# A change to a kernel

A Trainium2 kernel in raw Bass. Each change is traced through the code before it is run; then its result is given, and at the end why.

## The inputs

From the reference program:

~~~python
kernel_name = 'mk_cond_resid_d2_seqx_r4_2a4fdc'
~~~

The reference program's inputs, by name, type and shape:

~~~text
x: float32 [2, 1024, 256]
itok_B_0_2: int32 [2]
itok_B_0_15: int32 [2]
L0_cond_expert_wi: float32 [4, 256, 1024]
L0_cond_expert_wo: float32 [4, 1024, 256]
L0_cond_share_wi: float32 [3, 256, 1024]
L0_cond_share_wo: float32 [3, 1024, 256]
L0_cond_gate_vecs: float32 [3, 4]
L0_cond_gate_w1: float32 [1024, 256]
L0_cond_gate_w2: float32 [256, 4]
L1_cond_fc1_w: float32 [1024, 256]
L1_cond_fc1_b: float32 [1024]
L1_cond_fc2_w: float32 [192, 1024]
L1_cond_fc2_b: float32 [192]
L1_cond_experts_w: float32 [16, 64, 1024]
L1_cond_experts_b: float32 [16, 64]
~~~

## The kernel

This version passes the check below. Parts that the changes do not touch are left out, as marked.

~~~python
import concourse.bass as bass
from concourse import mybir
from contextlib import ExitStack
def residual_moe_program(nc, x, itok_gate, itok_part, expert_wi, expert_wo, share_wi, share_wo, gate_vecs,
                         gate_w1, gate_w2, fc1_w, fc1_b, fc2_w, fc2_b, experts_w, experts_b, out):
    f32 = mybir.dt.float32
    f32r = mybir.dt.float32r
    i32 = mybir.dt.int32
    ALU = mybir.AluOpType
    ACT = mybir.ActivationFunctionType
    AX = mybir.AxisListType
    P = 128
    B, S, D = x.shape
    F = share_wi.shape[2]
    SHARED = fc2_w.shape[0]
    NSH = share_wi.shape[0]
    NE = expert_wi.shape[0]
    NPART = experts_w.shape[0]
    T = 512
    TB = S // T
    DK = D // P
    NF = F // P
    J = NF // 2
    SHARPNESS = 10.0
    REST = SHARED - P
    Q = 32
    NQ = P // Q
    DJ, SJ = D // Q, SHARED // Q
    PASSES = [(0, 0, "share", 0), (0, 1, "share", 0), (1, 0, "share", 1), (1, 1, "share", 1),
              (2, 0, "first", None), (3, 0, "second", None), (4, 0, "share", 2), (4, 1, "share", 2),
              (5, 1, "first", None), (6, 1, "second", None), (7, 0, "last", None), (7, 1, "last", None)]
    NP = len(PASSES)
    NS = J * NP
    FIRST_PASS = [0, 2, 4, 5, 6, 8, 9, 10]
    NSETS = len(FIRST_PASS)
# ... lines 36 to 38 left out
    ROWS_PASS = L1_PASS + 1
    W_A11, W_A22, W_A12, W_S1, W_S2, W_S3, W_S4 = range(7)
    X_B11, X_B21, X_B22, X_T1, X_T2, X_T3, X_T4 = range(7)
    PRODUCTS = {"P1": (W_A11, X_B11, 0, True, False), "P2": (W_A12, X_B21, 0, False, True),
# ... lines 43 to 45 left out
    ORDER = ["P1", "P6", "P2", "P7", "P5", "P4", "P3"]
    BLOCK = {"11": (1, 0), "12": (1, 1), "21": (0, 0), "22": (0, 1)}
    USED = ["11", "21", "22", "12"]
    SUMS = ["U2", "U3", "22", "21", "12"]
    RING = 5
    X_BATCH = [0, 1, 0, 1]
    X_MADE = [[X_T1, X_T2, X_T3, X_T4], [X_B11, X_B21, X_B22, X_T2, X_T1, X_T3, X_T4],
              [X_B11, X_B21, X_T1, X_B22, X_T2, X_T3, X_T4], [X_B11, X_T1, X_B22, X_T2, X_T3, X_B21, X_T4]]
    LOW_DVE = [[X_T1, X_T2, X_T3, X_T4], [X_B11, X_B21, X_B22, X_T2, X_T1], [X_T3, X_T4], [X_T2, X_T3, X_B21]]
    LOW_POOL = [[], [X_T3, X_T4], [X_B11, X_B21, X_T1, X_B22, X_T2],
                [X_B11, X_T1, X_B22, X_T4]]
    X_STEP = [1, J, L1_STEP, L1_STEP + J]
    POOL_LOW = L1_STEP + 1
    def made_of(s):
        return ["11", "22", "21", "12"] if s else USED
    def up_count(s, name):
        return 4 + len(ORDER) * (s - 1) + ORDER.index(name) + 1 if s else 1 + USED.index(name)
    def sum_count(s, name):
        return len(SUMS) * (s - 1) + SUMS.index(name) + 1
    def made_count(s, blk):
        return 4 * s + made_of(s).index(blk) + 1
    def low_count(s, blk):
        return made_count(s, blk) - max(0, s - POOL_LOW)
    def used_count(s, blk):
        return 4 * s + USED.index(blk) + 1
    def ring(s, blk):
        return (made_count(s, blk) - 1) % RING
    def set_count(m, j):
        return J * m + 1 + (j if m else [1, 2, 3, 0].index(j))
    def dn_count(m, j):
        return J * m + j + 1
    ctx = ExitStack()
    with ctx:
        def sb(name, shape, dt=f32):
            return ctx.enter_context(nc.sbuf_tensor(name, shape, dt))
        def sem(name):
            return ctx.enter_context(nc.semaphore(name))
# ... lines 83 to 86 left out
        wd_hi = sb("wd_hi", [P, NF, D], f32r)
        wd_lo = sb("wd_lo", [P, NF, D], f32r)
# ... lines 89 to 91 left out
        hid_hi = sb("hid_hi", [P, RING, T], f32r)
        hid_lo = sb("hid_lo", [P, RING, T], f32r)
# ... lines 94 to 99 left out
        mix = sb("mix", [P, B * TB, DK, T])
# ... lines 101 to 104 left out
        ident = sb("ident", [P, P])
# ... lines 106 to 126 left out
        held = nc.dram_tensor("held_share", [NSH, B, TB, P, DK * T], f32, kind="Internal").ap()
        held_x = nc.dram_tensor("held_x", [B, TB * DK, P, T], f32, kind="Internal").ap()
        held_up = nc.dram_tensor("held_up", [J, P, 4 * P], f32, kind="Internal").ap()
        held_dn = nc.dram_tensor("held_dn", [J, P, 2 * D], f32, kind="Internal").ap()
        held_rows = nc.dram_tensor("held_rows", [P, NF * (D - SHARED)], f32, kind="Internal").ap()
        nat_x = mix[:, :, :, :].rearrange("p t k n -> p t (k n)").rearrange("p t (j d) -> p t j d", d=D)
        nat_y = stage_up[:, :, :, :].rearrange("p j s c -> p j (s c)").rearrange("p t (j d) -> p t j d", d=D)
        rows_v = stage_dn[:, 0:2, :].rearrange("p f d -> p (f d)").rearrange("p (f c) -> p f c", f=NF)
        def half(j, i):
            return stage_up[:, j, 4 * i:4 * i + 4, :].rearrange("p s c -> p (s c)")
        MIX_ORDER = [[0, 1, 2, 3], [0, 2, 3, 1]]
        one = [back[:, i, :] for i in range(4)]
        two = [spill[:, i, :] for i in range(4)]
        MIX_HOME = [[one, one, two, one],
                    [two, [half(0, 0), half(0, 1), half(1, 0), half(1, 1)], one,
                     [half(2, 0), half(2, 1), half(3, 0), half(3, 1)]]]
        T_HOME = [one, one, [x_raw[:, :]] + one[:3], two]
        def x_home(q):
            if q == 1:
                return tuple(spill[:, i, :] for i in range(4))
            return tuple(mix[:, TB * X_BATCH[q] + t, k, :] for t in range(TB) for k in range(DK))
        def x_of(q, op):
            b11, b21, _, b22 = x_home(q)
            t1, t2, t3, t4 = T_HOME[q]
            return {X_B11: b11, X_B21: b21, X_B22: b22, X_T1: t1, X_T2: t2, X_T3: t3, X_T4: t4}[op]
        def mixed(q, block):
            return 4 * (q - 2) + MIX_ORDER[q - 2].index(block) + 1
        def bank(name):
            return ctx.enter_context(nc.psum_tensor(name, [P, T], f32))
        up_ps = [bank(f"up_ps{i}") for i in range(3)]
        out_ps = [[bank(f"out_ps{t}{k}") for k in range(DK)] for t in range(TB)]
        aux_ps = bank("aux_ps")
        x_loaded = [sem(f"x_loaded{t}") for t in range(2 * TB)]
        x_blocks = [sem(f"x_blocks{t}") for t in range(TB)]
        up_loaded = [sem(f"up_loaded{j}") for j in range(J)]
        dn_loaded = [sem(f"dn_loaded{j}") for j in range(J)]
        raw_in = [sem(f"raw_in{i}") for i in range(2)]
        turned = sem("turned")
        turned_out = [sem(f"turned_out{i}") for i in range(2)]
# ... lines 166 to 170 left out
        out_stored = sem("out_stored")
# ... lines 172 to 194 left out
        rows_ready = sem("rows_ready")
        up_done = sem("up_done")
        p1_saved = sem("p1_saved")
        sum_done = sem("sum_done")
        gelu_done = sem("gelu_done")
        hi_done = sem("hi_done")
        hid_ready = sem("hid_ready")
        hid_pool = sem("hid_pool")
# ... lines 203 to 213 left out
        third_done = sem("third_done")
        part_done = sem("part_done")
        mix_part = sem("mix_part")
        mix_step = sem("mix_step")
        y_turned = sem("y_turned")
        y_rows = sem("y_rows")
        GATE_STEPS = 5
        GATE_TERMS = (1 + NSH) * DK
        GATE_PASSES = [[0, 2, 5, 6], [1, 3, 7, 9]]
        UP_SPLIT = {J * (FIRST_PASS[m] - 1) + 1 + j: (m, j) for m in range(1, NSETS) for j in range(J)}
        DN_SPLIT = {J * (FIRST_PASS[m] - 1) + 2 + j: (m, j) for m in range(1, NSETS) for j in range(J)}
        UP_SPLIT.update({0: (0, 2), 1: (0, 3), 2: (0, 0)})
        DN_SPLIT.update({j - 1: (0, j) for j in range(1, J)})
        ROWS_SPLIT = {J * L1_PASS + 2 + j: j for j in range(J)}
        RAW_AT = [8, 11, 14, 17, 20]
        TURN_AT = [10, 13, 16, 19, 21]
        KEEP_AT = [11, 14, 17, 20, 22]
        MIX = {29: 0, 31: 1, 33: 2, 35: 3}
        block = ctx.enter_context(nc.Block())
        def evacuated(t, p):
            return p + 1
        @block.sync
        def _(sp):
            def load_pair(j, wi, wo):
                cols = slice(2 * j * P, (2 * j + 2) * P)
                for k in range(DK):
                    sp.dma_start(stage_up[:, j, 2 * k:2 * k + 2, :],
                                 wi[k * P:(k + 1) * P, cols].rearrange("p (f c) -> p f c", c=P))\
                        .then_inc(up_loaded[j], 16)
            def load_pair_down(j, wi, wo):
                cols = slice(2 * j * P, (2 * j + 2) * P)
                sp.dma_start(stage_dn[:, 2 * j:2 * j + 2, :], wo[cols, :].rearrange("(f p) d -> p f d", p=P))\
                    .then_inc(dn_loaded[j], 16)
# ... lines 247 to 254 left out
            def load_x(t):
                src = x[1, t * T:(t + 1) * T, :].rearrange("(j i) (k q c) -> i j k q c", i=Q, k=DK, q=NQ)
                for k in range(DK):
                    for q in range(NQ):
                        dst = mix[q * Q:(q + 1) * Q, TB + t, k, :].rearrange("i (j c) -> i j c", c=Q)
                        sp.dma_start(dst, src[:, :, k, q, :]).then_inc(x_blocks[t], 16)
# ... lines 261 to 271 left out
            with nc.allow_non_contiguous_dma(reason="biases, one element a partition"):
                sp.dma_start(b1[:, :], fc1_b.rearrange("(f p) -> p f", p=P)).then_inc(bias_loaded, 16)
                for b in range(B):
                    row = gate_vecs[bass.ds(t_idx[b], 1), :].rearrange("a c -> (a c)")
                    sp.dma_start(gv[:, b, 0:4], row.partition_broadcast(P)).then_inc(gv_loaded, 16)
                    sp.dma_start(gv[:, b, 4:6], gv_flat[bass.ds(t_idx[b] * (NE + 1), 2)].partition_broadcast(P))\
                        .then_inc(gv_loaded, 16)
                    sp.dma_start(b2[:, b, 0:1], col(fc2_b[0:P])).then_inc(bias_loaded, 16)
                    sp.dma_start(b2[0:REST, b, 1:2], col(fc2_b[P:SHARED])).then_inc(bias_loaded, 16)
                    sp.dma_start(b2[REST:P, b, 1:2], experts_b[bass.ds(e_idx[b], 1), :].rearrange("a p -> p a"))\
                        .then_inc(bias_loaded, 16)
            def expert(e, b):
                at = bass.ds(t_idx[b] + e, 1)
                return (expert_wi[at, :, :].rearrange("a d f -> (a d) f"),
                        expert_wo[at, :, :].rearrange("a f d -> (a f) d"))
            def source(m):
                p = FIRST_PASS[m]
                _, b, kind, i = PASSES[p]
                if kind == "share":
                    return share_wi[i], share_wo[i]
                return expert(["first", "second"].index(kind), b)
# ... lines 293 to 318 left out
            def keep_turned(j):
                sp.wait_ge(turned, 2 * j + (2 if j < J else 1))
                if j < J:
                    sp.dma_start(held_up[j], back[:, 2, :]).then_inc(turned_out[0], 16)
                    sp.dma_start(held_dn[j], back[:, 3, :]).then_inc(turned_out[1], 16)
                else:
                    sp.dma_start(held_rows, back[:, 3, :]).then_inc(turned_out[1], 16)
            def load_turned(j):
                sp.wait_ge(turned_out[0], 16 * J)
                for k in range(DK):
                    sp.dma_start(half(j, 0)[:, k * 2 * P:(k + 1) * 2 * P], held_up[j, :, k * 2 * P:(k + 1) * 2 * P])\
                        .then_inc(up_loaded[j], 16)
            def load_turned_down(j):
                sp.wait_ge(turned_out[1], 16 * (J + 1))
                sp.dma_start(stage_dn[:, 2 * j:2 * j + 2, :], held_dn[j].rearrange("p (f d) -> p f d", f=2))\
                    .then_inc(dn_loaded[j], 16)
            def load_rows():
                sp.wait_ge(wd_ready, dn_count(L1_SET, 0))
                sp.dma_start(rows_v, held_rows.rearrange("p (f c) -> p f c", f=NF)).then_inc(rows_in, 16)
            def keep_x(b):
                if b:
                    sp.wait_ge(x_back, 4)
                    sp.dma_start(held_x[1].rearrange("n p t -> p n t"), spill[:, :, :]).then_inc(x_out[1], 16)
                else:
                    sp.wait_ge(x_kept, 3)
                    for i, src in enumerate([back[:, 0, :], back[:, 1, :], x_raw[:, :], back[:, 2, :]]):
                        sp.dma_start(held_x[0, i], src).then_inc(x_out[0], 16)
            def load_back(b, o):
# ... lines 347 to 363 left out
                elif o == 2:
                    sp.wait_ge(x_ready_pool[2], len(LOW_POOL[2]))
                    sp.wait_ge(x_ready[2], len(LOW_DVE[2]))
                else:
                    sp.wait_ge(wu_ready, set_count(L1_SET, 3))
                for i in [2, 3, 0, 1]:
                    src = held[i, b, t, :, k * T:(k + 1) * T] if i < NSH else held_x[b, block]
                    sp.dma_start(MIX_HOME[b][o][i], src).then_inc(held_in[4 * b + o], 16)
            def hold(p, t):
                _, b, _, i = PASSES[p]
                sp.wait_ge(out_taken[t], evacuated(t, p))
                sp.dma_start(held[i, b, t], spill[:, DK * t:DK * (t + 1), :].rearrange("p k n -> p (k n)"))\
                    .then_inc(held_out[t], 16)
            def store(b, n):
                t, k = divmod(n, DK)
                cols = slice(k * P, (k + 1) * P)
                out_rows = out.rearrange("b (n p) d -> p (b n) d", p=P)
                tile = TB * b + t
                sp.wait_ge(y_rows, 4 * b + n + 1)
                sp.dma_start(out_rows[:, 4 * tile:4 * tile + 4, cols], nat_y[:, tile, :, cols])\
                    .then_inc(out_stored, 16)
            for it in range(NS):
                p, j = divmod(it, J)
                if j == 0 and p and PASSES[p - 1][2] == "share":
                    hold(p - 1, 1)
                if it == 1:
# ... lines 390 to 429 left out
                if it == 41:
                    load_back(1, 3)
                if j == J - 1 and PASSES[p][2] == "share":
                    hold(p, 0)
                if it in (46, 47):
                    for n in range(2):
                        store(0, 2 * (it - 46) + n)
            for n in range(4):
                store(1, n)
            sp.wait_ge(out_stored, 16 * 4 * B)
        @block.gpsimd
        def _(pool):
            def weight_sums(m, j):
                a21, a11, a22, a12, s1, s2, s3, s4 = (stage_up[:, j, i, :] for i in range(8))
                before = 4 * (set_count(m, j) - 1)
                pool.wait_ge(up_loaded[j], 32 * (m + 1))
                pool.tensor_tensor(s1, a21, a22, ALU.add).then_inc(w_sums, 1)
                pool.tensor_tensor(s3, a11, a21, ALU.subtract).then_inc(w_sums, 1)
                pool.wait_ge(w_sums, before + 1)
                pool.tensor_tensor(s2, s1, a11, ALU.subtract).then_inc(w_sums, 1)
                pool.wait_ge(w_sums, before + 3)
                pool.tensor_tensor(s4, a12, s2, ALU.subtract).then_inc(w_sums, 1)
            def up_low(m, j):
                pool.wait_ge(wu_hi_done, set_count(m, j))
                pool.tensor_tensor(wu_lo[:, j, :, :], stage_up[:, j, 1:8, :], wu_hi[:, j, :, :].bitcast(f32),
                                   ALU.subtract).then_inc(wu_ready, 1)
            def down_low(m, j):
                fs = slice(2 * j, 2 * j + 2)
                pool.wait_ge(wd_hi_done, dn_count(m, j))
                pool.tensor_tensor(wd_lo[:, fs, :], stage_dn[:, fs, :], wd_hi[:, fs, :].bitcast(f32),
                                   ALU.subtract).then_inc(wd_ready, 1)
            def rows_low(j):
                fs = slice(2 * j, 2 * j + 2)
                pool.wait_ge(rows_hi_done, j + 1)
                pool.tensor_tensor(wd_lo[:, fs, SHARED:D], rows_v[:, fs, :], wd_hi[:, fs, SHARED:D].bitcast(f32),
                                   ALU.subtract).then_inc(rows_ready, 1)
            def x_sum(q, op):
                b11, b21, b12, b22 = x_home(q)
# ... lines 468 to 484 left out
            def x_low(q, op):
                pool.wait_ge(xhi_done[q], X_MADE[q].index(op) + 1)
                pool.tensor_tensor(x_lo[:, X_BATCH[q], op, :], x_of(q, op), x_hi[:, X_BATCH[q], op, :].bitcast(f32),
                                   ALU.subtract).then_inc(x_ready_pool[q], 1)
            def x_as_whole():
                pool.wait_ge(x_ready_pool[1], len(LOW_POOL[1]))
                pool.wait_ge(x_ready[1], len(LOW_DVE[1]))
                for n, op in enumerate([X_B11, X_B21, X_B22]):
                    pool.tensor_tensor(back[:, n, :], x_hi[:, 0, op, :].bitcast(f32), x_lo[:, 0, op, :].bitcast(f32),
                                       ALU.add).then_inc(x_kept, 1)
            def mixture(b, o):
                _, _, third, whole = MIX_HOME[b][o]
                pool.wait_ge(third_done, 4 * b + o + (0 if b else 1))
                pool.tensor_tensor(third, third, whole, ALU.add).then_inc(part_done, 1)
            def last_low(s):
                n = ring(s, "12")
                pool.wait_ge(hi_done, made_count(s, "12"))
                pool.tensor_tensor(hid_lo[:, n, :], c12[:, :], hid_hi[:, n, :].bitcast(f32), ALU.subtract)\
                    .then_inc(hid_pool, 1)
# ... lines 504 to 565 left out
        def _(pe):
            def product(ps, hi_w, lo_w, hi_m, lo_m, start, stop):
                pe.matmul(ps, hi_w, hi_m, start=start, stop=False, skip_group_check=True)
                pe.matmul(ps, hi_w, lo_m, start=False, stop=False, skip_group_check=True)
                return pe.matmul(ps, lo_w, hi_m, start=False, stop=stop, skip_group_check=True)
            def wait_x(q, op):
                if op in LOW_DVE[q]:
                    pe.wait_ge(x_ready[q], LOW_DVE[q].index(op) + 1)
                elif op in LOW_POOL[q]:
                    pe.wait_ge(x_ready_pool[q], LOW_POOL[q].index(op) + 1)
            def first(blk):
                c, t = BLOCK[blk]
                ps = [up_ps[0], up_ps[1], up_ps[2], aux_ps][USED.index(blk)]
                for k in range(DK):
# ... lines 580 to 587 left out
                    mm = product(ps[:, :], wu_hi[:, J - 1, w, :], wu_lo[:, J - 1, w, :], x_hi[:, b, op, :],
                                 x_lo[:, b, op, :], k == 0, k == DK - 1)
                mm.then_inc(up_done, 1)
            def up(s, name):
                if s >= NS:
                    return
                p, j = divmod(s, J)
                m, b, _, _ = PASSES[p]
                w, op, n, start, stop = PRODUCTS[name]
                if name == "P1":
                    if p == FIRST_PASS[m] or p == 1 and j == 0:
                        pe.wait_ge(wu_ready, set_count(m, j))
                    pe.wait_ge(hid_ready, low_count(s - 1, "11"))
                if name == "P6":
                    if s == 1:
                        pe.wait_ge(hid_ready, low_count(0, "21"))
                    else:
                        pe.wait_ge(sum_done, sum_count(s - 1, "21"))
                if name == "P5":
                    if s == 1:
                        pe.wait_ge(hid_ready, low_count(0, "22"))
                    else:
                        pe.wait_ge(sum_done, sum_count(s - 1, "12"))
                if name == "P2":
                    pe.wait_ge(p1_saved, s)
                if name == "P7":
                    pe.wait_ge(sum_done, sum_count(s, "U2"))
                if name == "P4":
                    pe.wait_ge(sum_done, sum_count(s, "U3"))
                if name == "P3":
                    pe.wait_ge(sum_done, sum_count(s, "22"))
                if s in X_STEP:
                    wait_x(X_STEP.index(s), op)
                product(up_ps[n][:, :], wu_hi[:, j, w, :], wu_lo[:, j, w, :], x_hi[:, b, op, :], x_lo[:, b, op, :],
                        start, stop).then_inc(up_done, 1)
            def down(s, blk, k):
                if s < 0:
                    return
                p, j = divmod(s, J)
                m = PASSES[p][0]
                c, t = BLOCK[blk]
                f = 2 * j + c
                if k == 0:
                    if blk == "11":
                        if p == FIRST_PASS[m]:
                            pe.wait_ge(wd_ready, dn_count(m, j))
                        if p == ROWS_PASS:
                            pe.wait_ge(rows_ready, j + 1)
                    if blk == "12" and s >= POOL_LOW:
                        pe.wait_ge(hid_pool, s - POOL_LOW + 1)
                    else:
                        pe.wait_ge(hid_ready, low_count(s, blk))
                    if j == 0 and p and blk in ("11", "22"):
                        pe.wait_ge(out_taken[t], evacuated(t, p - 1))
                if s == 0:
                    pe.wait_ge(t_made[0], 4 if (blk, k) == ("11", 1) else 3)
                cols = slice(k * P, (k + 1) * P)
                n = ring(s, blk)
                start = j == 0 and blk in ("11", "22")
                stop = j == J - 1 and blk in ("21", "12")
                mm = product(out_ps[t][k][:, :], wd_hi[:, f, cols], wd_lo[:, f, cols], hid_hi[:, n, :],
                             hid_lo[:, n, :], start, stop)
                if k == DK - 1:
                    mm.then_inc(down_done, 1)
            def last_operands(it):
                down(it, "11", 0)
                down(it, "11", 1)
                up(it + 1, "P1")
                down(it, "21", 0)
                down(it, "21", 1)
                up(it + 1, "P6")
                down(it, "22", 0)
                up(it + 1, "P2")
                down(it, "22", 1)
                up(it + 1, "P7")
                up(it + 1, "P5")
                down(it, "12", 0)
                up(it + 1, "P4")
                down(it, "12", 1)
                up(it + 1, "P3")
            def turn_x(t, k):
                for j in range(T // P):
                    if k == 0 and j % 2 == 0:
                        pe.wait_ge(x_loaded[2 * t + j // 2], 16)
                    mm = pe.transpose(out_ps[t][k][:, j * P:(j + 1) * P], nat_x[:, t, j, k * P:(k + 1) * P],
                                      ident[:, :])
                mm.then_inc(x_turned, 1)
            def turn_y(b, n):
                t, k = divmod(n, DK)
                pe.wait_ge(out_taken[t], evacuated(t, L1_PASS + b))
                if b or n:
                    pe.wait_ge(y_rows, 4 * b + n)
                else:
                    pe.wait_ge(gate_exp_done, B)
                for j in range(T // P):
                    cols = slice(j * P, (j + 1) * P)
                    mm = pe.transpose(aux_ps[:, cols], mix[:, TB * b + t, k, cols], ident[:, :])
                mm.then_inc(y_turned, 1)
            def gate_first(b):
                pe.wait_ge(gate_sums[b], GATE_TERMS)
                if b:
                    pe.wait_ge(gate_exp_done, b)
                for half in range(DK):
                    mm = pe.matmul(aux_ps[:, half * P:(half + 1) * P], gate_part[:, b, half * P:(half + 1) * P],
                                   ones[:, :], start=True, stop=True)
                mm.then_inc(gate_up, 1)
            def gate_second(b):
                if b == 0:
                    pe.wait_ge(gw_loaded, 32)
                pe.wait_ge(gate_hid_done, b + 1)
                for half in range(DK):
                    mm = pe.matmul(aux_ps[:, 0:4], gate_hid[:, half, :], gw2[:, half, :],
                                   start=(half == 0), stop=(half == DK - 1))
                mm.then_inc(gate_logits, 1)
            def warm(n):
                for _ in range(n):
                    pe.matmul(up_ps[2][:, 0:P], zeros[:, :], zeros[:, :], start=True, stop=True)
# ... lines 705 to 714 left out
            first("22")
            first("12")
            for it in range(NS):
                if it == X_STEP[3] - 1:
                    last_operands(it)
                    continue
                up(it + 1, "P1")
                if it == 40:
                    gate_second(1)
                down(it, "11", 0)
                up(it + 1, "P6")
                down(it, "11", 1)
                up(it + 1, "P2")
# ... lines 728 to 744 left out
                    gate_first(1)
                if it == 45:
                    turn_y(0, 1)
                if it == 46:
                    turn_y(0, 3)
                down(it, "12", 0)
                if it == NS - 1:
                    turn_y(1, 0)
                down(it, "12", 1)
            for n in range(1, 4):
                turn_y(1, n)
        @block.scalar
        def _(act):
            def load_first():
                for k in range(DK):
                    act.dma_start(stage_up[:, 0, 2 * k:2 * k + 2, :],
                                  share_wi[0][k * P:(k + 1) * P, 0:2 * P].rearrange("p (f c) -> p f c", c=P))\
                        .then_inc(up_loaded[0], 16)
                act.dma_start(stage_dn[:, 0:2, :], share_wo[0][0:2 * P, :].rearrange("(f p) d -> p f d", p=P))\
                    .then_inc(dn_loaded[0], 16)
            def save_p1(s):
                act.wait_ge(up_done, up_count(s, "P1"))
                if s > 1:
                    act.wait_ge(sum_done, sum_count(s - 1, "U2"))
                if s > L1_STEP:
                    act.wait_ge(hid_ready, low_count(s - 1, "11"))
                act.copy(p1_copy[:, :], up_ps[0][:, :]).then_inc(p1_saved, 1)
            def high(s, blk):
                c, _ = BLOCK[blk]
# ... lines 774 to 780 left out
                else:
                    act.wait_ge(sum_done, sum_count(s, blk))
                    src = {"22": c22, "21": c21, "12": c12}[blk][:, :]
                if s >= L1_STEP:
                    g = s - L1_STEP
                    if blk == "11":
                        act.wait_ge(sum_done, sum_count(s, "U2"))
                        dst = p1_copy[:, :]
                    else:
# ... lines 790 to 803 left out
            def up_high(m, j):
                act.wait_ge(w_sums, 4 * set_count(m, j))
                if (m, j) == (0, J - 1):
                    act.wait_ge(up_done, 4)
                if m:
                    act.wait_ge(up_done, up_count(J * (FIRST_PASS[m] - 1) + j, "P3"))
                act.copy(wu_hi[:, j, :, :], stage_up[:, j, 1:8, :]).then_inc(wu_hi_done, 1)
            def down_high(m, j):
                fs = slice(2 * j, 2 * j + 2)
                act.wait_ge(dn_loaded[j], 16 * (m + 1))
                if m:
                    act.wait_ge(down_done, used_count(J * (FIRST_PASS[m] - 1) + j, "12"))
                act.copy(wd_hi[:, fs, :], stage_dn[:, fs, :]).then_inc(wd_hi_done, 1)
            def rows_high(j):
                fs = slice(2 * j, 2 * j + 2)
                if j == 0:
                    act.wait_ge(rows_in, 16)
                act.wait_ge(down_done, used_count(J * L1_PASS + j, "12"))
                act.copy(wd_hi[:, fs, SHARED:D], rows_v[:, fs, :]).then_inc(rows_hi_done, 1)
            def x_highs(q, *ops):
                for op in ops:
                    if op in (X_T1, X_T2, X_T3, X_T4):
                        act.wait_ge(t_made[q], 1 + [X_T1, X_T2, X_T3, X_T4].index(op))
                    elif q == 1:
                        act.wait_ge(x_back, 4)
                        act.wait_ge(up_done, 4)
                    else:
                        act.wait_ge(mix_step, mixed(q, {X_B11: 0, X_B21: 1, X_B22: 3}[op]))
                    act.copy(x_hi[:, X_BATCH[q], op, :], x_of(q, op)).then_inc(xhi_done[q], 1)
            def third(b, o):
                act.wait_ge(gate_step, GATE_STEPS * (b + 1))
                at = MIX_HOME[b][o][2]
                act.wait_ge(held_in[4 * b + o], 16 * 4)
                act.activation(at, at, ACT.Copy, scale=gate[:, b, 3:4]).then_inc(third_done, 1)
            def take_out(p, t):
                _, b, kind, i = PASSES[p]
                s = J * p + J - 1
                act.wait_ge(down_done, used_count(s, "21" if t == 0 else "12"))
                if kind == "share":
                    if p:
                        act.wait_ge(held_out[t], 16 * (2 * i + b))
                    else:
                        act.wait_ge(x_ready[1], len(LOW_DVE[1]))
                        act.wait_ge(x_ready_pool[1], len(LOW_POOL[1]))
                        act.wait_ge(x_out[1], 16)
                    for c in range(B):
                        if t == 0 and p > GATE_PASSES[c][0]:
                            act.wait_ge(gate_sums[c], DK * sum(g < p for g in GATE_PASSES[c]))
                    for k in range(DK):
                        op = act.copy(spill[:, DK * t + k, :], out_ps[t][k][:, :])
                else:
                    if t == 0:
                        act.wait_ge(pair_step, 5 * B)
                    for k in range(DK):
                        op = act.activation(mix[:, TB * b + t, k, :], out_ps[t][k][:, :], ACT.Copy,
                                            scale=pair_w[:, b, 0:1])
                op.then_inc(out_taken[t], 1)
            def y_copy(b, n):
                t, k = divmod(n, DK)
                if b == 0 and n == 0:
                    act.wait_ge(wu_ready, set_count(L1_SET, J - 1))
                    act.wait_ge(x_ready[3], len(LOW_DVE[3]))
                    act.wait_ge(x_ready_pool[3], len(LOW_POOL[3]))
                    act.wait_ge(mix_step, 4 * B)
                act.wait_ge(y_turned, 4 * b + n + 1)
                act.copy(nat_y[:, TB * b + t, :, k * P:(k + 1) * P],
                         aux_ps[:, :].rearrange("p (j c) -> p j c", c=P)).then_inc(y_rows, 1)
            def exp_of_logits(b):
                act.wait_ge(gate_step, GATE_STEPS * b + 2)
                act.activation(gate_exp[:, b, :], aux_ps[:, 0:4], ACT.Exp, bias=gate_bias[:, b:b + 1])\
                    .then_inc(gate_exp_done, 1)
            def gate_relu(b):
                act.wait_ge(gate_up, b + 1)
                act.activation(gate_hid[:, :, :].rearrange("p k n -> p (k n)"), aux_ps[:, 0:DK * P], ACT.Relu)\
                    .then_inc(gate_hid_done, 1)
            def first_high(n):
                t, k = divmod(n, DK)
                act.wait_ge(x_turned, n + 1)
                b, op = [(0, X_B11), (0, X_B21), (1, 0), (0, X_B22)][n]
                act.copy(x_hi[:, b, op, :], out_ps[t][k][:, :]).then_inc(first_x_hi, 1)
            load_first()
            first_high(0)
# ... lines 886 to 888 left out
            act.wait_ge(x_turned, 3)
            act.copy(x_raw[:, :], out_ps[1][0][:, :]).then_inc(raw_kept, 1)
            first_high(2)
            first_high(3)
# ... lines 893 to 970 left out
                if it == 42:
                    x_highs(3, X_B22, X_T2, X_T3)
                if it in (45, 46):
                    y_copy(0, 2 * (it - 45) + 1)
            for n in range(4):
                y_copy(1, n)
        @block.vector
        def _(dve):
            def total(s, name):
                if name == "U2":
                    dve.wait_ge(p1_saved, s)
                    dve.wait_ge(up_done, up_count(s, "P6"))
                    if s > 1:
                        dve.wait_ge(sum_done, sum_count(s - 1, "12"))
                    out_, ps, other = u2, up_ps[1], p1_copy
                elif name == "U3":
                    dve.wait_ge(up_done, up_count(s, "P7"))
                    dve.wait_ge(sum_done, sum_count(s, "U2"))
                    out_, ps, other = u3, up_ps[1], u2
                elif name == "22":
                    dve.wait_ge(up_done, up_count(s, "P5"))
                    dve.wait_ge(sum_done, sum_count(s, "U3"))
                    out_, ps, other = c22, up_ps[2], u3
                elif name == "21":
                    dve.wait_ge(up_done, up_count(s, "P4"))
                    out_, ps, other = c21, up_ps[1], u2
                else:
                    dve.wait_ge(up_done, up_count(s, "P3"))
                    if s > POOL_LOW:
                        dve.wait_ge(hid_pool, s - POOL_LOW)
                    out_, ps, other = c12, up_ps[2], u2
                dve.tensor_tensor(out_[:, :], ps[:, :], other[:, :], ALU.add).then_inc(sum_done, 1)
            def low(s, blk):
                dve.wait_ge(hi_done, made_count(s, blk))
                n = ring(s, blk)
                hi = hid_hi[:, n, :].bitcast(f32)
                if s < L1_STEP:
                    src = {"11": up_ps[0], "22": c22, "21": c21, "12": c12}[blk]
                    if s == 0:
                        src = [up_ps[0], up_ps[1], up_ps[2], aux_ps][USED.index(blk)]
                    dve.scalar_tensor_tensor(out=hid_lo[:, n, :], in0=src[:, :], scalar=0.0, in1=hi, op0=ALU.max,
                                             op1=ALU.subtract).then_inc(hid_ready, 1)
                else:
                    src = {"11": p1_copy, "22": c22, "21": c21, "12": c12}[blk]
                    dve.tensor_tensor(hid_lo[:, n, :], src[:, :], hi, ALU.subtract).then_inc(hid_ready, 1)
            def take_out(p, t):
                _, b, kind, _ = PASSES[p]
                s = J * p + J - 1
                dve.wait_ge(down_done, used_count(s, "21" if t == 0 else "12"))
                if kind == "last" and b == 0 and t == 0:
                    dve.wait_ge(bias_loaded, 16 * (1 + 3 * B))
                for k in range(DK):
                    dst = mix[:, TB * b + t, k, :]
                    if kind == "second":
                        if k == 0:
                            dve.wait_ge(out_taken[t], evacuated(t, p - 1))
                        op = dve.scalar_tensor_tensor(out=dst, in0=out_ps[t][k][:, :], scalar=pair_w[:, b, 1:2],
                                                      in1=dst, op0=ALU.mult, op1=ALU.add)
                    else:
                        op = dve.scalar_tensor_tensor(out=dst, in0=out_ps[t][k][:, :], scalar=b2[:, b, k:k + 1],
                                                      in1=dst, op0=ALU.add, op1=ALU.add)
                op.then_inc(out_taken[t], 1)
            def pair_bias_steps():
                dve.wait_ge(gv_loaded, 32 * B)
                for b in range(B):
                    dve.tensor_reduce(pair_max[:, b:b + 1], gv[:, b, 0:4], AX.X, ALU.max).then_inc(pair_step, 1)
                dve.wait_ge(pair_step, B)
                dve.tensor_scalar(pair_bias[:, :], pair_max[:, :], -SHARPNESS, None, ALU.mult).then_inc(pair_step, B)
            def pair_weight_steps():
                dve.wait_ge(pair_exp_done, B)
                for b in range(B):
                    dve.tensor_reduce(pair_sum[:, b:b + 1], pair_exp[:, b, 0:4], AX.X, ALU.add)\
                        .then_inc(pair_step, 1)
                dve.wait_ge(pair_step, 3 * B)
                dve.reciprocal(pair_inv[:, :], pair_sum[:, :]).then_inc(pair_step, B)
                dve.wait_ge(pair_step, 4 * B)
                for b in range(B):
                    dve.tensor_scalar(pair_w[:, b, :], pair_exp[:, b, 4:6], pair_inv[:, b:b + 1], None, ALU.mult)\
                        .then_inc(pair_step, 1)
            def token():
                p = GATE_PASSES[1][-1]
                b = PASSES[p][1]
                dve.wait_ge(down_done, used_count(J * p + J - 1, "21"))
                dve.wait_ge(out_taken[0], evacuated(0, p - 1))
                for k in range(DK):
                    dve.scalar_tensor_tensor(out=gate_token[:, k:k + 1], in0=out_ps[0][k][:, 0:1],
                                             scalar=pair_w[:, b, 1:2], in1=mix[:, TB * b, k, 0:1], op0=ALU.mult,
                                             op1=ALU.add).then_inc(token_done, 1)
            def gate_terms(p):
                _, b, kind, i = PASSES[p]
# ... lines 1061 to 1083 left out
            def gate_maximum(b):
                dve.wait_ge(gate_logits, b + 1)
                dve.tensor_reduce(gate_max[:, b:b + 1], aux_ps[:, 0:4], AX.X, ALU.max).then_inc(gate_step, 1)
                dve.wait_ge(gate_step, GATE_STEPS * b + 1)
                dve.tensor_scalar(gate_bias[:, b:b + 1], gate_max[:, b:b + 1], -1.0, None, ALU.mult)\
                    .then_inc(gate_step, 1)
            def gate_softmax(b):
                dve.wait_ge(gate_exp_done, b + 1)
                dve.tensor_reduce(gate_sum[:, b:b + 1], gate_exp[:, b, :], AX.X, ALU.add).then_inc(gate_step, 1)
                dve.wait_ge(gate_step, GATE_STEPS * b + 3)
                dve.reciprocal(gate_inv[:, b:b + 1], gate_sum[:, b:b + 1]).then_inc(gate_step, 1)
                dve.wait_ge(gate_step, GATE_STEPS * b + 4)
                dve.tensor_scalar(gate[:, b, :], gate_exp[:, b, :], gate_inv[:, b:b + 1], None, ALU.mult)\
                    .then_inc(gate_step, 1)
            def mixture(b, o, *steps):
                t, k = divmod(MIX_ORDER[b][o], DK)
                at = mix[:, TB * b + t, k, :]
                s0, s1, s2, whole = MIX_HOME[b][o]
                n = 4 * b + o
                for step in steps:
                    if step == 0:
                        dve.wait_ge(gate_step, GATE_STEPS * (b + 1))
                        dve.wait_ge(held_in[n], 16 * 4)
                        dve.scalar_tensor_tensor(out=s2, in0=s2, scalar=gate[:, b, 3:4], in1=whole, op0=ALU.mult,
                                                 op1=ALU.add).then_inc(mix_part, 1)
                    elif step == 1:
                        if (b, o) == (1, 0):
                            dve.wait_ge(mix_part, 2 * n + 1)
                        else:
                            dve.wait_ge(part_done, n + 1 - b)
                        if t == 1:
                            dve.wait_ge(out_taken[1], evacuated(1, GATE_PASSES[b][-1] if b else 5))
                        dve.scalar_tensor_tensor(out=at, in0=at, scalar=gate[:, b, 0:1], in1=s2, op0=ALU.mult,
                                                 op1=ALU.add).then_inc(mix_part, 1)
                    elif step == 2:
                        dve.wait_ge(mix_part, 2 * n + 1 + b)
                        dve.scalar_tensor_tensor(out=at, in0=s0, scalar=gate[:, b, 1:2], in1=at, op0=ALU.mult,
                                                 op1=ALU.add).then_inc(mix_part, 1)
                    else:
                        dve.wait_ge(mix_part, 2 * n + 2 + b)
                        dve.scalar_tensor_tensor(out=at, in0=s1, scalar=gate[:, b, 2:3], in1=at, op0=ALU.mult,
                                                 op1=ALU.add).then_inc(mix_step, 1)
            def x_lows(q, *ops):
                for op in ops:
                    dve.wait_ge(xhi_done[q], X_MADE[q].index(op) + 1)
                    dve.tensor_tensor(x_lo[:, X_BATCH[q], op, :], x_of(q, op), x_hi[:, X_BATCH[q], op, :].bitcast(f32),
                                      ALU.subtract).then_inc(x_ready[q], 1)
            def first_low(n):
                t, k = divmod(n, DK)
                b, op = [(0, X_B11), (0, X_B21), (1, 0), (0, X_B22)][n]
                dve.wait_ge(first_x_hi, n + 1)
                src = x_raw[:, :] if n == 2 else out_ps[t][k][:, :]
                dve.tensor_tensor(x_lo[:, b, op, :], src, x_hi[:, b, op, :].bitcast(f32), ALU.subtract)\
                    .then_inc(first_x, 1)
# ... lines 1138 to 1150 left out
            def x_back_turn(t, k):
                if k == 0:
                    dve.wait_ge(x_blocks[t], 16 * DK * NQ)
                dve.transpose(spill[:, DK * t + k, :], mix[:, TB + t, k, :]).then_inc(x_back, 1)
            def turn(j):
                if j:
                    dve.wait_ge(turned_out[0], 16 * min(j, J))
                    dve.wait_ge(turned_out[1], 16 * j)
                if j < J:
                    dve.wait_ge(raw_in[0], 16 * NQ * DK * (j + 1))
                    dve.transpose(back[:, 2, :], back[:, 0, :]).then_inc(turned, 1)
                    dve.wait_ge(raw_in[1], 16 * NQ * 4 * (j + 1))
                else:
                    dve.wait_ge(raw_in[1], 16 * NQ * (4 * J + DJ - SJ))
                dve.transpose(back[:, 3, :], back[:, 1, :]).then_inc(turned, 1)
# ... lines 1166 to 1181 left out
            for it in range(NS):
# ... lines 1183 to 1223 left out
                if it == 41:
                    mixture(1, 1, 3)
                if it == 42:
                    mixture(1, 3, 2)
                if s < NS:
                    low(s, "22")
                if j == J - 1 and PASSES[p][2] in ("second", "last") and p != 10:
                    take_out(p, 0)
                if s < NS:
                    total(s, "12")
                if it == 28:
                    gate_maximum(0)
                if s < NS:
# ... lines 1237 to 1256 left out
                    mixture(1, 2, 1, 2)
                if it == 42:
                    mixture(1, 3, 3)
                    x_lows(3, X_T2, X_T3, X_B21)
                if it in TURN_AT:
                    turn(TURN_AT.index(it))
            take_out(NP - 1, 1)
_INS = ['x', 'itok_B_0_2', 'itok_B_0_15', 'L0_cond_expert_wi', 'L0_cond_expert_wo', 'L0_cond_share_wi',
        'L0_cond_share_wo', 'L0_cond_gate_vecs', 'L0_cond_gate_w1', 'L0_cond_gate_w2', 'L1_cond_fc1_w',
        'L1_cond_fc1_b', 'L1_cond_fc2_w', 'L1_cond_fc2_b', 'L1_cond_experts_w', 'L1_cond_experts_b']
def kernel(**inputs):
    import numpy as _np
    import concourse.bacc as _bacc
    from concourse import mybir as _mybir
# ... lines 1271 to 1273 left out
    for name in _INS:
        a = _np.ascontiguousarray(inputs[name])
        arrays[f"in_{name}_dram"] = a
        args.append(nc.dram_tensor(f"in_{name}_dram", a.shape, _mybir.dt.from_np(a.dtype), kind="ExternalInput").ap())
    x = inputs['x']
    args.append(nc.dram_tensor("out_0_dram", x.shape, _mybir.dt.float32, kind="ExternalOutput").ap())
# ... lines 1280 to 1283 left out
~~~

## The check

Each version is built for the chip and then run in the instruction-level simulator with its race detector on. The run must end, and the outputs must be finite and agree with the reference within bounds. A version can fail by a data race, a semaphore race, a deadlock, NaN or inf, wrong values, a read of memory that it has not written, or a refusal by the build. The simulator fills memory that was never written with NaN and refuses most reads of bytes that still belong to an earlier tile.

## Change 1, to the kernel above

~~~diff
--- before.py
+++ after.py
@@ -130,6 +130,7 @@
         held_dn = nc.dram_tensor("held_dn", [J, P, 2 * D], f32, kind="Internal").ap()
         held_rows = nc.dram_tensor("held_rows", [P, NF * (D - SHARED)], f32, kind="Internal").ap()
         nat_x = mix[:, :, :, :].rearrange("p t k n -> p t (k n)").rearrange("p t (j d) -> p t j d", d=D)
+        out_rows = out.rearrange("b (n p) d -> p (b n) d", p=P)
         nat_y = stage_up[:, :, :, :].rearrange("p j s c -> p j (s c)").rearrange("p t (j d) -> p t j d", d=D)
         rows_v = stage_dn[:, 0:2, :].rearrange("p f d -> p (f d)").rearrange("p (f c) -> p f c", f=NF)
         def half(j, i):
@@ -156,6 +157,9 @@
         up_ps = [bank(f"up_ps{i}") for i in range(3)]
         out_ps = [[bank(f"out_ps{t}{k}") for k in range(DK)] for t in range(TB)]
         aux_ps = bank("aux_ps")
+        LAST_PS = [[(up_ps[0], 0), (up_ps[0], D), (aux_ps, 0), (aux_ps, D)],
+                   [(up_ps[1], 0), (up_ps[1], D), (up_ps[2], 0), (out_ps[0][0], 0)]]
+        LAST_ROWS = [(0, 0, 2), (0, 2, 2), (1, 0, 2), (1, 2, 1), (1, 3, 1)]
         x_loaded = [sem(f"x_loaded{t}") for t in range(2 * TB)]
         x_blocks = [sem(f"x_blocks{t}") for t in range(TB)]
         up_loaded = [sem(f"up_loaded{j}") for j in range(J)]
@@ -217,6 +221,8 @@
         mix_step = sem("mix_step")
         y_turned = sem("y_turned")
         y_rows = sem("y_rows")
+        rows_done = sem("rows_done")
+        y_done = sem("y_done")
         GATE_STEPS = 5
         GATE_TERMS = (1 + NSH) * DK
         GATE_PASSES = [[0, 2, 5, 6], [1, 3, 7, 9]]
@@ -374,13 +380,16 @@
                 sp.wait_ge(out_taken[t], evacuated(t, p))
                 sp.dma_start(held[i, b, t], spill[:, DK * t:DK * (t + 1), :].rearrange("p k n -> p (k n)"))\
                     .then_inc(held_out[t], 16)
-            def store(b, n):
+            def store(n):
                 t, k = divmod(n, DK)
                 cols = slice(k * P, (k + 1) * P)
-                out_rows = out.rearrange("b (n p) d -> p (b n) d", p=P)
-                tile = TB * b + t
-                sp.wait_ge(y_rows, 4 * b + n + 1)
-                sp.dma_start(out_rows[:, 4 * tile:4 * tile + 4, cols], nat_y[:, tile, :, cols])\
+                sp.wait_ge(y_rows, n + 1)
+                sp.dma_start(out_rows[:, 4 * t:4 * t + 4, cols], nat_y[:, t, :, cols]).then_inc(out_stored, 16)
+            def store_rows(i):
+                t, c, n = LAST_ROWS[i]
+                tile = TB + t
+                sp.wait_ge(y_done, i + 1)
+                sp.dma_start(out_rows[:, 4 * tile + c:4 * tile + c + n, :], nat_y[:, tile, c:c + n, :])\
                     .then_inc(out_stored, 16)
             for it in range(NS):
                 p, j = divmod(it, J)
@@ -433,10 +442,10 @@
                     hold(p, 0)
                 if it in (46, 47):
                     for n in range(2):
-                        store(0, 2 * (it - 46) + n)
-            for n in range(4):
-                store(1, n)
-            sp.wait_ge(out_stored, 16 * 4 * B)
+                        store(2 * (it - 46) + n)
+            for i in range(4):
+                store_rows(i)
+            sp.wait_ge(out_stored, 16 * 9)
         @block.gpsimd
         def _(pool):
             def weight_sums(m, j):
@@ -644,7 +653,7 @@
                 cols = slice(k * P, (k + 1) * P)
                 n = ring(s, blk)
                 start = j == 0 and blk in ("11", "22")
-                stop = j == J - 1 and blk in ("21", "12")
+                stop = j == J - (2 if p == NP - 1 else 1) and blk in ("21", "12")
                 mm = product(out_ps[t][k][:, :], wd_hi[:, f, cols], wd_lo[:, f, cols], hid_hi[:, n, :],
                              hid_lo[:, n, :], start, stop)
                 if k == DK - 1:
@@ -675,14 +684,53 @@
             def turn_y(b, n):
                 t, k = divmod(n, DK)
                 pe.wait_ge(out_taken[t], evacuated(t, L1_PASS + b))
-                if b or n:
-                    pe.wait_ge(y_rows, 4 * b + n)
-                else:
+                ps = out_ps[t][k] if b else aux_ps
+                if b == 0 and n:
+                    pe.wait_ge(y_rows, n)
+                elif b == 0:
                     pe.wait_ge(gate_exp_done, B)
                 for j in range(T // P):
                     cols = slice(j * P, (j + 1) * P)
-                    mm = pe.transpose(aux_ps[:, cols], mix[:, TB * b + t, k, cols], ident[:, :])
+                    mm = pe.transpose(ps[:, cols], mix[:, TB * b + t, k, cols], ident[:, :])
                 mm.then_inc(y_turned, 1)
+            def down_rows(blk):
+                s = NS - 1
+                c, t = BLOCK[blk]
+                f = 2 * (J - 1) + c
+                if blk == "11":
+                    pe.wait_ge(rows_ready, J)
+                if blk == "12":
+                    pe.wait_ge(hid_pool, s - POOL_LOW + 1)
+                else:
+                    pe.wait_ge(hid_ready, low_count(s, blk))
+                n = ring(s, blk)
+                start = blk in ("11", "22")
+                for i in range(4):
+                    if blk == "11" and i == 2:
+                        pe.wait_ge(y_rows, 4)
+                    if blk == "22" and i == 2:
+                        pe.wait_ge(sum_done, sum_count(s, "12"))
+                    if blk == "22" and i == 3:
+                        pe.wait_ge(y_rows, 5)
+                    ps, at = LAST_PS[t][i]
+                    ps = ps[:, at:at + D]
+                    cols = slice(i * P, (i + 1) * P)
+                    pe.matmul(ps, hid_hi[:, n, cols], wd_hi[:, f, :], start=start and at == 0, stop=False,
+                              skip_group_check=True)
+                    pe.matmul(ps, hid_hi[:, n, cols], wd_lo[:, f, :], start=False, stop=False, skip_group_check=True)
+                    mm = pe.matmul(ps, hid_lo[:, n, cols], wd_hi[:, f, :], start=False, stop=not start,
+                                   skip_group_check=True)
+                    if not start:
+                        mm.then_inc(rows_done, 1)
+            def last_step():
+                down_rows("11")
+                down_rows("21")
+                turn_y(1, 0)
+                turn_y(1, 1)
+                down_rows("22")
+                turn_y(1, 2)
+                turn_y(1, 3)
+                down_rows("12")
             def gate_first(b):
                 pe.wait_ge(gate_sums[b], GATE_TERMS)
                 if b:
@@ -718,6 +766,9 @@
                 if it == X_STEP[3] - 1:
                     last_operands(it)
                     continue
+                if it == NS - 1:
+                    last_step()
+                    continue
                 up(it + 1, "P1")
                 if it == 40:
                     gate_second(1)
@@ -748,11 +799,7 @@
                 if it == 46:
                     turn_y(0, 3)
                 down(it, "12", 0)
-                if it == NS - 1:
-                    turn_y(1, 0)
                 down(it, "12", 1)
-            for n in range(1, 4):
-                turn_y(1, n)
         @block.scalar
         def _(act):
             def load_first():
@@ -866,8 +913,9 @@
                     act.wait_ge(x_ready_pool[3], len(LOW_POOL[3]))
                     act.wait_ge(mix_step, 4 * B)
                 act.wait_ge(y_turned, 4 * b + n + 1)
+                ps = out_ps[t][k] if b else aux_ps
                 act.copy(nat_y[:, TB * b + t, :, k * P:(k + 1) * P],
-                         aux_ps[:, :].rearrange("p (j c) -> p j c", c=P)).then_inc(y_rows, 1)
+                         ps[:, :].rearrange("p (j c) -> p j c", c=P)).then_inc(y_rows, 1)
             def exp_of_logits(b):
                 act.wait_ge(gate_step, GATE_STEPS * b + 2)
                 act.activation(gate_exp[:, b, :], aux_ps[:, 0:4], ACT.Exp, bias=gate_bias[:, b:b + 1])\
@@ -974,6 +1022,9 @@
                     y_copy(0, 2 * (it - 45) + 1)
             for n in range(4):
                 y_copy(1, n)
+            act.wait_ge(y_done, len(LAST_ROWS))
+            act.dma_start(out_rows[:, 4 * TB * B - 1:4 * TB * B, :], nat_y[:, TB * B - 1, 3:4, :])\
+                .then_inc(out_stored, 16)
         @block.vector
         def _(dve):
             def total(s, name):
@@ -1015,7 +1066,7 @@
                     dve.tensor_tensor(hid_lo[:, n, :], src[:, :], hi, ALU.subtract).then_inc(hid_ready, 1)
             def take_out(p, t):
                 _, b, kind, _ = PASSES[p]
-                s = J * p + J - 1
+                s = J * p + J - (2 if p == NP - 1 else 1)
                 dve.wait_ge(down_done, used_count(s, "21" if t == 0 else "12"))
                 if kind == "last" and b == 0 and t == 0:
                     dve.wait_ge(bias_loaded, 16 * (1 + 3 * B))
@@ -1030,6 +1081,15 @@
                         op = dve.scalar_tensor_tensor(out=dst, in0=out_ps[t][k][:, :], scalar=b2[:, b, k:k + 1],
                                                       in1=dst, op0=ALU.add, op1=ALU.add)
                 op.then_inc(out_taken[t], 1)
+            def add_rows(i):
+                t, c, n = LAST_ROWS[i]
+                at = nat_y[:, TB + t, c:c + n, :]
+                ps, col = LAST_PS[t][c]
+                dve.wait_ge(rows_done, 4 * t + c + n)
+                if c == 0:
+                    dve.wait_ge(y_rows, 4 + DK * (t + 1))
+                dve.tensor_tensor(at, ps[:, col:col + n * D].rearrange("p (j d) -> p j d", d=D), at, ALU.add)\
+                    .then_inc(y_done, 1)
             def pair_bias_steps():
                 dve.wait_ge(gv_loaded, 32 * B)
                 for b in range(B):
@@ -1227,7 +1287,7 @@
                     mixture(1, 3, 2)
                 if s < NS:
                     low(s, "22")
-                if j == J - 1 and PASSES[p][2] in ("second", "last") and p != 10:
+                if j == J - 1 and PASSES[p][2] == "second":
                     take_out(p, 0)
                 if s < NS:
                     total(s, "12")
@@ -1260,7 +1320,11 @@
                     x_lows(3, X_T2, X_T3, X_B21)
                 if it in TURN_AT:
                     turn(TURN_AT.index(it))
+                if it == NS - 2:
+                    take_out(NP - 1, 0)
             take_out(NP - 1, 1)
+            for i in range(len(LAST_ROWS)):
+                add_rows(i)
 _INS = ['x', 'itok_B_0_2', 'itok_B_0_15', 'L0_cond_expert_wi', 'L0_cond_expert_wo', 'L0_cond_share_wi',
         'L0_cond_share_wo', 'L0_cond_gate_vecs', 'L0_cond_gate_w1', 'L0_cond_gate_w2', 'L1_cond_fc1_w',
         'L1_cond_fc1_b', 'L1_cond_fc2_w', 'L1_cond_fc2_b', 'L1_cond_experts_w', 'L1_cond_experts_b']
~~~

### Trace

1. The diff, in order.
   - `out_rows` moves to kernel scope.
   - `LAST_PS` names banks for the last step: `up_ps[0]`, `aux_ps` for t=0; `up_ps[1]`, `up_ps[2]`, `out_ps[0][0]` for t=1. `LAST_ROWS` has five entries.
   - New semaphores are `rows_done` and `y_done`.
   - `store` handles b=0 only; `store_rows` handles b=1; the final count is `16 * 9`.
   - `down` stops at j = J-2 in the last pass.
   - `turn_y(1, n)` writes `out_ps[t][k]`.
   - `down_rows` and `last_step` replace the TensorE body at it = NS-1; the trailing `turn_y` calls go.
   - `y_copy` reads the matching bank; ScalarE issues one output DMA.
   - `take_out(NP-1, ·)` waits on a step one earlier; `add_rows` is added.

2. Sizes. `[1, 2, 3, 0].index(j)` gives J = 4, so NF = 8 and NS = 48. The four turned tiles per batch, `x_home` and the `nat_y` view give DK = 2, TB = 2, D = 256, B = 2. Pass 11 holds steps 44 to 47, and `L1_PASS` is 10, since `turn_y` takes `evacuated(t, L1_PASS + b)` for the last passes 10 and 11.

3. Is the arithmetic of the last step the same? Formerly `down` put d on partitions with `wd` stationary. `down_rows` calls `pe.matmul(ps, hid_hi[:, n, cols], wd_hi[:, f, :], ...)`, so by `lhsT.T @ rhs` the result is [128 tokens, 256 d]. The three terms hi·hi, hi·lo and lo·hi match `product`. f = 7 serves "11" and "12", f = 6 serves "21" and "22", as in `down`. Token j*128+p of a tile sits at `nat_y[p, tile, j, :]`, the same place `turn_y` and `y_copy` give it. Bias is added once, in `take_out`. The sums agree.

4. Does a `start` clear something still needed? `start=start and at == 0`. In `up_ps[0]`, i=0 clears the whole bank's bits and writes columns 0–255; i=1 has start=False on columns 256–511, whose bits are clear. The Trainium skill's PSUM page states that a matmul without `first_mm` overwrites where the bit is clear and adds where set. So the first of i=1's matmuls overwrites and the next two add; "21" adds onto all. `aux_ps` and `up_ps[1]` repeat this; `up_ps[2]` and `out_ps[0][0]` each begin with their own start. No second start falls in an open bank.

5. Who still reads these banks when step 47 writes them?
   - `up_ps[0]`: the consumers are `save_p1` and the "11" activation. `high` is partly left out, but its destination for "11" is `p1_copy`, and `low(47, "11")` reads `p1_copy` after `hi_done`. `down_rows("11")` waits `hid_ready` at 4*47+1-6 = 183, which follows.
   - `aux_ps`: `pe.wait_ge(y_rows, 4)` before i=2 follows `y_copy(0, 3)`.
   - `up_ps[1]`: "22" waits only for 184, and `low` of "22" precedes "21" in `made_of`. Can `total(47, "21")` still be reading? `down_rows("21")` comes earlier on TensorE and waits 185, which lies after `sum_done` for "21". Closed.
   - `up_ps[2]`: `pe.wait_ge(sum_done, sum_count(s, "12"))` asks 5*46+5 = 235, after both "22" and "12" sums.
   - `out_ps[0][0]`: `turn_y(1, 0)` wrote it and `y_copy(1, 0)` reads it; `pe.wait_ge(y_rows, 5)` covers that copy.

6. The early evacuation. For p = 11, `take_out` has s = 46: t=0 waits `down_done` at 4*46+2 = 186 and t=1 at 188. Steps 0 to 45 give 184, and step 46 adds "11", "21", "22", "12" in that order. `down` stops its groups at j = 2, so the banks close with what is read. `out_taken` reaches 12 in each case after pass 10's 11, which `down(44, ...)` already required. `turn_y(1, n)` waits for 12 before overwriting `out_ps[t][k]`.

7. Could the earlier write of `mix[:, TB + t, k, :]` hit a reader of the mixed input? VectorE's, ScalarE's and Pool's splits of set 3 read it, but TensorE's `wait_x` at step 44 asks for `x_ready[3]` and `x_ready_pool[3]`, and the count 186 is later. That orders them.

8. Does anything still wait for step 47's vanished `down_done` increments? Printed waits reach `used_count(46, "12")` = 188 in `take_out`, and `rows_high` reaches step 43. The ring: step 47 is made as 189 to 192 and takes slots 3, 4, 0, 1; slot 1 last held made 187, which is step 46's "21". No need for step 47 arises there; the exact wait in `high` is left out.

9. Does the new order deadlock? At it = 46 VectorE issues `total(47, "12")`, then late in the body `take_out(11, 0)`, which needs only `down(46, "21")`. TensorE's step 47 does "11", "21" (needing `rows_ready` 4, `y_rows` 4), then turns 0 and 1, needing `out_taken[0]` 12. ScalarE copies them: `y_rows` 5, 6. "22" needs 5. Turns 2 and 3 need `out_taken[1]` 12, issued by VectorE before any `add_rows`. "12" needs `hid_pool` at 47-41+1 = 7, from `last_low(47)`. VectorE's it = 47 body is partly left out; its printed parts skip `s < NS` work. No cycle shows.

10. `add_rows`, all five trips: `rows_done` 2, 4, 6, 7, 8, against 4 increments from "21" and 4 from "12". For i=0 `y_rows` ≥ 6 and for i=2 `y_rows` ≥ 8, so both k halves of tiles 2 and 3 are written. Entry (0,2,2) reads `aux_ps[:, 0:512]`; (1,2,1) reads `up_ps[2][:, 0:256]`; (1,3,1) reads `out_ps[0][0][:, 0:256]`. While VectorE reads `up_ps[0]`, TensorE's further writes are in other banks; at count 7 TensorE writes only `out_ps[0][0]`. No bank conflict. One PSUM and one SBUF input on VectorE is legal.

11. Stores. b=0 makes 4, `store_rows` 4, ScalarE 1: 9 × 16 = 144. Rows: tiles 2 and 3 cover 8–9, 10–11, 12–13, 14, and ScalarE writes 15 from `nat_y[:, 3, 3:4]` after `y_done` 5. Each output row is stored once, and the final wait asks the full sum.

12. `nat_y` tiles 2 and 3 overlay `stage_up`'s mixture homes; `y_copy(0, 0)` waits `mix_step` 8 and `wu_ready`, earlier on the same engine than `y_copy(1, n)`. Those bytes are free.

13. Weighing: no fault was found. The riskiest access is `down_rows("22")` into `up_ps[1]`, closed by the `hid_ready` 185 wait taken in `down_rows("21")`; next is the reuse of `out_ps[0][0]`, closed by `pe.wait_ge(y_rows, 5)`. The forecast is a pass, with residual doubt in the left-out loop lines.

Verdict before the run: it passes the check (chance of passing: 89 in 100).

### Result

The version passed the check.

## Why change 1 passed

A near version failed with a data race:

~~~text
PsumBankConflict: PSUM bank conflict (core 0): DVE READ(up_ps1) and the earlier PE WRITE(up_ps1) both use PSUM bank 1, partitions 0-31, and nothing orders them: the earlier instruction is PE instruction #2245 and engine DVE is only synchronized with PE instructions through #2242.
Prior Instruction I-4226 :  PE Matmult out=[dt.float32@up_ps1_set+256:[[512, 128], [1, 256]]] in=[dt.float32r@wd_hi_set+1792:[[2048, 128], [1, 256]], dt.float32r@hid_lo_set+640:[[2560, 128], [1, 128]]] start_tensor_calc=False stop_tensor_calc=True tile_size=(128, 128) tile_position=(0, 0)  update:S[rows_done]++1
[cut]
~~~

From that version to this one (the hunks that bear on the fault; 3 others are left out):

~~~diff
--- before.py
+++ after.py
@@ -158,5 +158,7 @@
         out_ps = [[bank(f"out_ps{t}{k}") for k in range(DK)] for t in range(TB)]
         aux_ps = bank("aux_ps")
-        LAST_PS = [[up_ps[0], aux_ps], [up_ps[1], up_ps[2]]]
+        LAST_PS = [[(up_ps[0], 0), (up_ps[0], D), (aux_ps, 0), (aux_ps, D)],
+                   [(up_ps[1], 0), (up_ps[1], D), (up_ps[2], 0), (out_ps[0][0], 0)]]
+        LAST_ROWS = [(0, 0, 2), (0, 2, 2), (1, 0, 2), (1, 2, 1), (1, 3, 1)]
         x_loaded = [sem(f"x_loaded{t}") for t in range(2 * TB)]
         x_blocks = [sem(f"x_blocks{t}") for t in range(TB)]
@@ -710,7 +711,10 @@
                     if blk == "22" and i == 2:
                         pe.wait_ge(sum_done, sum_count(s, "12"))
-                    ps = LAST_PS[t][i // 2][:, (i % 2) * D:(i % 2 + 1) * D]
+                    if blk == "22" and i == 3:
+                        pe.wait_ge(y_rows, 5)
+                    ps, at = LAST_PS[t][i]
+                    ps = ps[:, at:at + D]
                     cols = slice(i * P, (i + 1) * P)
-                    pe.matmul(ps, hid_hi[:, n, cols], wd_hi[:, f, :], start=start and i % 2 == 0, stop=False,
+                    pe.matmul(ps, hid_hi[:, n, cols], wd_hi[:, f, :], start=start and at == 0, stop=False,
                               skip_group_check=True)
                     pe.matmul(ps, hid_hi[:, n, cols], wd_lo[:, f, :], start=False, stop=False, skip_group_check=True)
@@ -1078,10 +1082,12 @@
                                                       in1=dst, op0=ALU.add, op1=ALU.add)
                 op.then_inc(out_taken[t], 1)
-            def add_rows(t, c):
-                at = nat_y[:, TB + t, c, :]
-                dve.wait_ge(rows_done, 4 * t + c + 1)
+            def add_rows(i):
+                t, c, n = LAST_ROWS[i]
+                at = nat_y[:, TB + t, c:c + n, :]
+                ps, col = LAST_PS[t][c]
+                dve.wait_ge(rows_done, 4 * t + c + n)
                 if c == 0:
                     dve.wait_ge(y_rows, 4 + DK * (t + 1))
-                dve.tensor_tensor(at, LAST_PS[t][c // 2][:, (c % 2) * D:(c % 2 + 1) * D], at, ALU.add)\
+                dve.tensor_tensor(at, ps[:, col:col + n * D].rearrange("p (j d) -> p j d", d=D), at, ALU.add)\
                     .then_inc(y_done, 1)
             def pair_bias_steps():
@@ -1318,7 +1324,6 @@
                     take_out(NP - 1, 0)
             take_out(NP - 1, 1)
-            for t in range(TB):
-                for c in range(4):
-                    add_rows(t, c)
+            for i in range(len(LAST_ROWS)):
+                add_rows(i)
 _INS = ['x', 'itok_B_0_2', 'itok_B_0_15', 'L0_cond_expert_wi', 'L0_cond_expert_wo', 'L0_cond_share_wi',
         'L0_cond_share_wo', 'L0_cond_gate_vecs', 'L0_cond_gate_w1', 'L0_cond_gate_w2', 'L1_cond_fc1_w',
~~~

The easiest place to break is VectorE adding a bank while TensorE still writes another part of it. The Trainium skill's PSUM page forbids two engines in one bank and quadrant at once, even at disjoint columns. `dve.wait_ge(rows_done, 4 * t + c + n)` and `LAST_ROWS` keep it: entry (1, 0, 2) waits for 6, so both `up_ps[1]` halves are complete. Entries (1, 2, 1) and (1, 3, 1) wait for 7 and 8, in separate banks, `up_ps[2]` and `out_ps[0][0]`.

The near version had `dve.wait_ge(rows_done, 4 * t + c + 1)`. For t = 1, c = 0 that is 5, met after i = 0 of "12", while i = 1 still wrote `up_ps[1]` columns 256 to 511. The message matches: write at `up_ps1_set+256`, `wd_hi_set+1792` (f = 7), `hid_lo_set+640` (slot 1, i = 1), PE #2245 with VectorE ordered only through #2242, three matmuls earlier.

For t = 0 the same early read was covered there: `y_rows` 6 follows `turn_y(1, 1)`, which TensorE issues after `down_rows("21")`. For t = 1, `y_rows` 8 follows only `turn_y(1, 3)`, issued before `down_rows("12")`. Columns c = 2 in `up_ps[2]` would likely conflict alike; not run.

On a chip. No chip run of this version is shown, and a pass in the simulator leaves that open.

The trace in hindsight. The forecast was right. Step 10 decided it: the waits 2, 4, 6, 7, 8 recount correctly, and at 7 TensorE writes only `out_ps[0][0]`. Step 13 put the reuse of `up_ps[1]` first, while the near version broke at the bank read that step 10 closed. Steps 5, 8 and 9 leaned on left-out parts of `high` and of the loops; the pass settles these doubts for the simulator: no deadlock at step 47 and no missing ring wait.

To carry over. When an engine's per-piece adds drain PSUM that TensorE still fills without waiting for them, check that each wait covers the last write to the whole bank in the quadrants read, not just the columns read; pieces to be read early need a bank or quadrant of their own, or a TensorE wait for the read before its next write to that bank and quadrant.
